# Zero-filling of the scatter-add copies in DRAM: when it starts during setup, and how it is issued during the first scatter pass

A Trainium2 kernel in raw Bass, reviewed for correctness before it was run.

## The reference

~~~python
import numpy as np
import jax
import jax.numpy as jnp
def _softmax(x, axis=-1):
    return jax.nn.softmax(x, axis=axis)
def _gelu(x):
    return jax.nn.gelu(x, approximate=True)
def _silu(x):
    return jax.nn.silu(x)
def _sigmoid(x):
    return jax.nn.sigmoid(x)
def _layernorm(x, axis=-1, eps=1e-05):
    m = jnp.mean(x, axis=axis, keepdims=True)
    v = jnp.var(x, axis=axis, keepdims=True)
    return (x - m) / jnp.sqrt(v + eps)
def _scatter_add(tgt, idx, src, axis=0):
    return tgt.at[idx].add(src)
def _segment_sum(src, seg, n):
    return jax.ops.segment_sum(src, seg, n)
kernel_name = 'mk_gnn_resnorm_d4_gnn_r16_47c2c6'
def setup_inputs(seed: int=0):
    np.random.seed(seed)
    _w = jnp.asarray
    def _rec_inputs():
        import jax
        import jax.numpy as jnp
        _gk = jax.random.key(seed)
        x = -0.0002117 + 1 * jax.random.normal(jax.random.fold_in(_gk, 1), (12500, 128), jnp.float32)
        src = jax.random.randint(jax.random.fold_in(_gk, 2), (200000,), 0, 12500, jnp.int32)
        dst = jax.random.randint(jax.random.fold_in(_gk, 3), (200000,), 0, 12500, jnp.int32)
        _o = jnp.argsort(dst, stable=True)
        src = src[_o]
        dst = dst[_o]
        edge_type_8 = jax.random.randint(jax.random.fold_in(_gk, 13), (200000,), 0, 8, jnp.int32)
        edge_weight = jax.random.uniform(jax.random.fold_in(_gk, 14), (200000,), jnp.float32, 0.0, 1)
        return (x, src, dst, edge_type_8, edge_weight)
    x, src, dst, edge_type_8, edge_weight = _rec_inputs()
    def _L0_gnn_setup():
        import jax, jax.numpy as jnp
        import numpy as np
        N_NODES = 12500
        N_EDGES = 400000
        NUM_CLASS = 128
        HIDDEN = 256
        def spmm(edge_row, edge_col, edge_val, m):
            gathered = edge_val[:, None] * m[edge_col]
            return jax.ops.segment_sum(gathered, edge_row, num_segments=N_NODES)
        key = jax.random.key(seed)
        k1, k2, k3, k4, k5, k6 = jax.random.split(key, 6)
        x = jax.random.normal(k1, (N_NODES, NUM_CLASS), dtype=jnp.float32)
        edge_row = jax.random.randint(k2, (N_EDGES,), 0, N_NODES, dtype=jnp.int32)
        edge_col = jax.random.randint(k3, (N_EDGES,), 0, N_NODES, dtype=jnp.int32)
        edge_val = jax.random.uniform(k4, (N_EDGES,), dtype=jnp.float32)
        W1 = jax.random.normal(k5, (NUM_CLASS, HIDDEN), dtype=jnp.float32) / np.sqrt(NUM_CLASS)
        W2 = jax.random.normal(k6, (HIDDEN, NUM_CLASS), dtype=jnp.float32) / np.sqrt(HIDDEN)
        return {'x': x, 'edge_row': edge_row, 'edge_col': edge_col, 'edge_val': edge_val, 'W1': W1, 'W2': W2}
    _L0_gnn_all = _L0_gnn_setup()
    _L0_gnn_in = {k: v for k, v in _L0_gnn_all.items() if k in ('W1', 'W2')}
    del _L0_gnn_all
    def _L1_gnn_setup():
        import jax, jax.numpy as jnp
        import numpy as np
        N_NODES = 6250
        N_EDGES = 37500
        IN_FEAT = 128
        OUT_FEAT = 128
        NUM_RELS = 8
        NUM_BASES = 4
        key = jax.random.key(seed)
        ks = jax.random.split(key, 8)
        h = jax.random.normal(ks[0], (N_NODES, IN_FEAT), dtype=jnp.float32)
        weight = jax.random.normal(ks[1], (NUM_BASES, IN_FEAT, OUT_FEAT), dtype=jnp.float32) * (1.0 / np.sqrt(IN_FEAT))
        w_comp = jax.random.normal(ks[2], (NUM_RELS, NUM_BASES), dtype=jnp.float32) * (1.0 / np.sqrt(NUM_BASES))
        root_weight = jax.random.normal(ks[3], (IN_FEAT, OUT_FEAT), dtype=jnp.float32) * (1.0 / np.sqrt(IN_FEAT))
        bias = jnp.zeros((OUT_FEAT,), dtype=jnp.float32)
        src = jax.random.randint(ks[4], (N_EDGES,), 0, N_NODES, dtype=jnp.int32)
        dst = jax.random.randint(ks[5], (N_EDGES,), 0, N_NODES, dtype=jnp.int32)
        rel_type = jax.random.randint(ks[6], (N_EDGES,), 0, NUM_RELS, dtype=jnp.int32)
        return {'h': h, 'weight': weight, 'w_comp': w_comp, 'root_weight': root_weight, 'bias': bias, 'src': src, 'dst': dst, 'rel_type': rel_type}
    _L1_gnn_all = _L1_gnn_setup()
    _L1_gnn_in = {k: v for k, v in _L1_gnn_all.items() if k in ('weight', 'w_comp', 'root_weight', 'bias')}
    del _L1_gnn_all
    def _L2_gnn_setup():
        import jax, jax.numpy as jnp
        import numpy as np
        SQRT_C = 1.0
        EPS = 1e-15
        MAX_TANH_ARG = 15.0
        def _artanh(x):
            x = jnp.clip(x, -1.0 + 1e-07, 1.0 - 1e-07)
            return jnp.arctanh(x)
        def logmap0(x):
            norm = jnp.maximum(jnp.linalg.norm(x, axis=-1, keepdims=True), EPS)
            return _artanh(SQRT_C * norm) * x / (SQRT_C * norm)
        def expmap0(u):
            norm = jnp.maximum(jnp.linalg.norm(u, axis=-1, keepdims=True), EPS)
            t = jnp.clip(SQRT_C * norm, -MAX_TANH_ARG, MAX_TANH_ARG)
            return jnp.tanh(t) * u / (SQRT_C * norm)
        key = jax.random.key(seed)
        kx, kw, ks, kd, ke = jax.random.split(key, 5)
        N, E, D = (6250, 100000, 128)
        x = 0.03 * jax.random.normal(kx, (N, D), dtype=jnp.float32)
        W = jax.random.normal(kw, (D, D), dtype=jnp.float32) / np.sqrt(D)
        b = jnp.zeros((D,), dtype=jnp.float32)
        edge_src = jax.random.randint(ks, (E,), 0, N, dtype=jnp.int64)
        edge_dst = jax.random.randint(kd, (E,), 0, N, dtype=jnp.int64)
        edge_w = jax.random.uniform(ke, (E,), dtype=jnp.float32) / 16.0
        return {'x': x, 'W': W, 'b': b, 'edge_src': edge_src, 'edge_dst': edge_dst, 'edge_w': edge_w}
    _L2_gnn_all = _L2_gnn_setup()
    _L2_gnn_in = {k: v for k, v in _L2_gnn_all.items() if k in ('W', 'b')}
    del _L2_gnn_all
    def _L3_gnn_setup():
        import jax, jax.numpy as jnp
        import numpy as np
        N_NODES = 6250
        N_EDGES = 100000
        F_IN = 128
        HEADS = 8
        C_HEAD = 16
        NEG_SLOPE = 0.2
        key = jax.random.key(seed)
        ks = jax.random.split(key, 5)
        x = jax.random.normal(ks[0], (N_NODES, F_IN), dtype=jnp.float32)
        edge_index = jax.random.randint(ks[1], (2, N_EDGES), 0, N_NODES, dtype=jnp.int64)
        W = jax.random.normal(ks[2], (F_IN, HEADS * C_HEAD), dtype=jnp.float32) * 0.05
        att_src = jax.random.normal(ks[3], (HEADS, C_HEAD), dtype=jnp.float32) * 0.1
        att_dst = jax.random.normal(ks[4], (HEADS, C_HEAD), dtype=jnp.float32) * 0.1
        bias = jnp.zeros((HEADS * C_HEAD,), dtype=jnp.float32)
        return {'x': x, 'edge_index': edge_index, 'W': W, 'att_src': att_src, 'att_dst': att_dst, 'bias': bias}
    _L3_gnn_all = _L3_gnn_setup()
    _L3_gnn_in = {k: v for k, v in _L3_gnn_all.items() if k in ('W', 'att_src', 'att_dst', 'bias')}
    del _L3_gnn_all
    return {'x': x, 'src': src, 'dst': dst, 'edge_type_8': edge_type_8, 'edge_weight': edge_weight, 'L0_gnn_W1': _L0_gnn_in['W1'], 'L0_gnn_W2': _L0_gnn_in['W2'], 'L1_gnn_weight': _L1_gnn_in['weight'], 'L1_gnn_w_comp': _L1_gnn_in['w_comp'], 'L1_gnn_root_weight': _L1_gnn_in['root_weight'], 'L1_gnn_bias': _L1_gnn_in['bias'], 'L2_gnn_W': _L2_gnn_in['W'], 'L2_gnn_b': _L2_gnn_in['b'], 'L3_gnn_W': _L3_gnn_in['W'], 'L3_gnn_att_src': _L3_gnn_in['att_src'], 'L3_gnn_att_dst': _L3_gnn_in['att_dst'], 'L3_gnn_bias': _L3_gnn_in['bias']}
def reference(x, src, dst, edge_type_8, edge_weight, L0_gnn_W1, L0_gnn_W2, L1_gnn_weight, L1_gnn_w_comp, L1_gnn_root_weight, L1_gnn_bias, L2_gnn_W, L2_gnn_b, L3_gnn_W, L3_gnn_att_src, L3_gnn_att_dst, L3_gnn_bias):
    import jax
    import jax.numpy as jnp
    def _L0_gnn_ref(x, edge_row, edge_col, edge_val, W1, W2):
        import jax, jax.numpy as jnp
        import numpy as np
        N_NODES = 12500
        N_EDGES = 400000
        NUM_CLASS = 128
        HIDDEN = 256
        def spmm(edge_row, edge_col, edge_val, m):
            gathered = edge_val[:, None] * m[edge_col]
            return jax.ops.segment_sum(gathered, edge_row, num_segments=N_NODES)
        h = spmm(edge_row, edge_col, edge_val, x @ W1)
        h = jax.nn.relu(h)
        out = spmm(edge_row, edge_col, edge_val, h @ W2)
        return out
    def _L1_gnn_ref(h, weight, w_comp, root_weight, bias, src, dst, rel_type):
        import jax, jax.numpy as jnp
        import numpy as np
        N_NODES = 6250
        N_EDGES = 37500
        IN_FEAT = 128
        OUT_FEAT = 128
        NUM_RELS = 8
        NUM_BASES = 4
        B, I, O = weight.shape
        R = w_comp.shape[0]
        W = (w_comp @ weight.reshape(B, I * O)).reshape(R, I, O)
        proj = jnp.einsum('ni,rio->nro', h, W)
        msg = proj[src, rel_type]
        agg = jax.ops.segment_sum(msg, dst, num_segments=h.shape[0])
        out = h @ root_weight + agg + bias
        return jax.nn.relu(out)
    def _L2_gnn_ref(x, W, b, edge_src, edge_dst, edge_w):
        import jax, jax.numpy as jnp
        import numpy as np
        SQRT_C = 1.0
        EPS = 1e-15
        MAX_TANH_ARG = 15.0
        def _artanh(x):
            x = jnp.clip(x, -1.0 + 1e-07, 1.0 - 1e-07)
            return jnp.arctanh(x)
        def logmap0(x):
            norm = jnp.maximum(jnp.linalg.norm(x, axis=-1, keepdims=True), EPS)
            return _artanh(SQRT_C * norm) * x / (SQRT_C * norm)
        def expmap0(u):
            norm = jnp.maximum(jnp.linalg.norm(u, axis=-1, keepdims=True), EPS)
            t = jnp.clip(SQRT_C * norm, -MAX_TANH_ARG, MAX_TANH_ARG)
            return jnp.tanh(t) * u / (SQRT_C * norm)
        N = x.shape[0]
        h = logmap0(x)
        h = h @ W + b
        msgs = edge_w[:, None] * h[edge_src]
        h = jax.ops.segment_sum(msgs, edge_dst, num_segments=N)
        h = jax.nn.relu(h)
        h = expmap0(h)
        h = jax.nn.relu(h)
        return h
    def _L3_gnn_ref(x, edge_index, W, att_src, att_dst, bias):
        import jax, jax.numpy as jnp
        import numpy as np
        N_NODES = 6250
        N_EDGES = 100000
        F_IN = 128
        HEADS = 8
        C_HEAD = 16
        NEG_SLOPE = 0.2
        N = x.shape[0]
        H, C = att_src.shape
        xp = (x @ W).reshape(N, H, C)
        a_src = jnp.einsum('nhc,hc->nh', xp, att_src)
        a_dst = jnp.einsum('nhc,hc->nh', xp, att_dst)
        src, dst = (edge_index[0], edge_index[1])
        e = jax.nn.leaky_relu(a_src[src] + a_dst[dst], NEG_SLOPE)
        m = jax.ops.segment_max(e, dst, num_segments=N)
        m = jnp.where(jnp.isfinite(m), m, jnp.zeros_like(m))
        ex = jnp.exp(e - m[dst])
        denom = jax.ops.segment_sum(ex, dst, num_segments=N)
        alpha = ex / (denom[dst] + 1e-16)
        msg = xp[src] * alpha[:, :, None]
        out = jax.ops.segment_sum(msg, dst, num_segments=N).reshape(N, H * C)
        return out + bias
    edge_index = jnp.stack([src, dst])
    x = _layernorm(x + _L0_gnn_ref(x, src, dst, edge_weight, L0_gnn_W1, L0_gnn_W2), axis=-1)
    x = _layernorm(x + _L1_gnn_ref(x, L1_gnn_weight, L1_gnn_w_comp, L1_gnn_root_weight, L1_gnn_bias, src, dst, edge_type_8), axis=-1)
    x = _layernorm(x + _L2_gnn_ref(x, L2_gnn_W, L2_gnn_b, src, dst, edge_weight), axis=-1)
    x = _layernorm(x + _L3_gnn_ref(x, edge_index, L3_gnn_W, L3_gnn_att_src, L3_gnn_att_dst, L3_gnn_bias), axis=-1)
    return x
_drawn_inputs = setup_inputs
def setup_inputs(seed=0):
    import zlib
    import numpy as np
    out = dict(_drawn_inputs(seed))
    spreads = {'L1_gnn_bias': (0.0, 0.349), 'L2_gnn_b': (0.0, 0.468), 'L3_gnn_bias': (0.0, 0.1)}
    factors = {'L3_gnn_att_src': 3.832, 'L3_gnn_att_dst': 8.0}
    for name, (base, spread) in spreads.items():
        noise = np.random.default_rng([zlib.crc32(name.encode()), seed]).standard_normal(out[name].shape)
        drawn = base * np.exp(spread * noise) if base else spread * noise
        out[name] = jnp.asarray(drawn.astype(out[name].dtype))
    for name, factor in factors.items():
        out[name] = (out[name] * factor).astype(out[name].dtype)
    return out
~~~

## The kernel before

This version passed the check below.

Parts that the change does not touch are left out, as marked.

~~~python
import numpy as np
from contextlib import ExitStack
import concourse.bass as bass
from concourse import mybir
F32 = mybir.dt.float32
I32 = mybir.dt.int32
BF16 = mybir.dt.bfloat16
ALU = mybir.AluOpType
ACT = mybir.ActivationFunctionType
AX = mybir.AxisListType
P = 128
N = 12500
E = 200000
D = 128
HID = 256
RELS, BASES = 8, 4
HEADS, CH = 8, 16
K = 8
GE = K * P
NG = -(-E // GE)
RING = 4
assert NG % RING == 0
CHUNKS = NG * K
EB = -(-CHUNKS // P)
EC = EB * P
FULL = E // P
REST = E - FULL * P
LAST_ROW = FULL - (EB - 1) * P
WIN = P
TILES = -(-N // P)
BT = 7
BW = BT * P
NB = TILES // BT
assert NB * BT == TILES and NB % 2 == 0
TAIL = N - (TILES - 1) * P
NPAD = (TILES + 1) * P
ROW5 = D + HEADS
COPIES = 4
assert K % COPIES == 0
PER_COPY = K // COPIES
TRASH = TILES * P
BIG = 1.0e30
EPS = 1e-5
NEG = 0.2
CLIP = float(np.float32(1.0 - 1e-7))
ME, DEN, STW = 0, 8, 16
AD = 32
AHEAD = 3
def gnn_kernel(nc, x, src, dst, edge_type_8, edge_weight, W1, W2, Vb, w_comp, root, bias1,
# ... lines 50 to 52 left out
    with ctx:
        def sb(name, shape, dt=F32):
            return ctx.enter_context(nc.sbuf_tensor(name, shape, dt))
        def sem(name):
            if name not in sems:
                sems[name] = ctx.enter_context(nc.semaphore(name))
            return sems[name]
        gcn_table = nc.dram_tensor("gcn_table", (NPAD, D), F32, kind="Internal").ap()
        rel_table = nc.dram_tensor("rel_table", (TILES * P * RELS, D), F32, kind="Internal").ap()
        hyp_table = nc.dram_tensor("hyp_table", (TILES * P, D), F32, kind="Internal").ap()
        att_table = nc.dram_tensor("att_table", (TILES * P, ROW5), F32, kind="Internal").ap()
        rows0 = nc.dram_tensor("rows0", (NPAD, D), F32, kind="Internal").ap()
        src_pad = nc.dram_tensor("src_pad", (NG * GE,), I32, kind="Internal").ap()
        dst_pad = nc.dram_tensor("dst_pad", (NG * GE,), I32, kind="Internal").ap()
        copies = [[nc.dram_tensor(f"copy{i}_{r}", (NPAD, D), F32, kind="Internal").ap()
                   for r in range(COPIES)] for i in range(2)]
        rows1 = nc.dram_tensor("rows1", (TILES * P, D), F32, kind="Internal").ap()
        rows2 = nc.dram_tensor("rows2", (TILES * P, D), F32, kind="Internal").ap()
        rows3 = nc.dram_tensor("rows3", (TILES * P, D), F32, kind="Internal").ap()
        acc = sb("acc", [P, NPAD])
        state = sb("state", [P, NPAD])
        ring = sb("ring", [P, RING, K, ROW5])
        idx = sb("idx", [P, RING, K], I32)
# ... lines 76 to 131 left out
        psum = ctx.enter_context(nc.psum_tensor("psum", [P, 8, 512], F32))
        def pblk(u):
            return psum[:, 2 * u:2 * u + 2, :].rearrange("p b c -> p (b c)")[:, 0:BW]
        def fence():
            nums = sorted(s.num for s in sems.values())
            assert nums == list(range(nums[0], nums[-1] + 1)), nums
            nc.all_engine_barrier(sems_to_clear=range(nums[0], nums[-1] + 1))
        class Chain:
            def __init__(self, eng, name):
                self.eng, self.sem, self.n = eng, sem(name), 0
                self.off = 0
            def __call__(self, ins):
                ins.then_inc(self.sem, 1)
                self.n += 1
                self.eng.wait_ge(self.sem, self.off + self.n)
            def mark(self, ins):
                ins.then_inc(self.sem, 1)
                self.n += 1
                return self.n
            def need(self, n):
                self.eng.wait_ge(self.sem, self.off + n)
            def loop(self, it, per):
                self.off, self.per, self.n = it * per, per, 0
            def end(self):
                assert self.n == self.per, (self.n, self.per)
        for name in ("load", "copied", "made", "fin", "dve", "pe", "act", "pool", "issued",
                     "slot", "staged", "g0", "g1", "g2", "g3", "selected", "added",
                     "h1", "h1r", "proj", "projused", "tstored0", "tstored1",
# ... lines 160 to 172 left out
        LISTS = ((RS, srcT), (R5, relT), (RD, dstT), (RW, wT), (R6, startT), (R7, lastT))
        QUARTERS = -(-EB // 4)
        with nc.Block() as block:
            @block.sync
            def _(sp):
                sp.wait_ge(sem("made"), 4)
                for i, a in ((RS, src), (RT, edge_type_8), (RD, dst), (RW, edge_weight)):
                    to = raw3(i) if i == RW else raw3(i).bitcast(I32)
                    sp.dma_start(to[:, 0:EB - 1, :],
                                 edges(a, 0, (EB - 1) * P).rearrange("(b r p) -> r b p", r=P, p=P)
                                 ).then_inc(sem("load"), 16)
                    sp.dma_start(to[0:LAST_ROW, EB - 1, :],
                                 edges(a, (EB - 1) * P, LAST_ROW).rearrange("(r p) -> r p", p=P)
                                 ).then_inc(sem("load"), 16)
                    sp.dma_start(to[LAST_ROW:LAST_ROW + 1, EB - 1, 0:REST],
                                 a[FULL * P:E].rearrange("(a n) -> a n", a=1)
                                 ).then_inc(sem("load"), 16)
                sp.dma_start(W1s[:, :], W1).then_inc(sem("copied"), 16)
                sp.dma_start(W2s[:, :, :], W2.rearrange("(h p) n -> p h n", p=P)).then_inc(sem("copied"), 16)
                sp.dma_start(Vs[:, :, :], Vb.rearrange("b i o -> i b o")).then_inc(sem("copied"), 16)
                sp.dma_start(comp[:, :], w_comp.rearrange("r b -> (r b)").partition_broadcast(P)
                             ).then_inc(sem("copied"), 16)
                sp.dma_start(root_s[:, :], root).then_inc(sem("copied"), 16)
                sp.dma_start(bias1_s[:, :], bias1.rearrange("(a n) -> a n", a=1)).then_inc(sem("copied"), 16)
                sp.dma_start(Whyp[:, :], W_hyp).then_inc(sem("copied"), 16)
                sp.dma_start(bhyp[:, :], b_hyp.partition_broadcast(P)).then_inc(sem("copied"), 16)
                sp.dma_start(Watt[:, 0:D], W_att).then_inc(sem("copied"), 16)
                sp.dma_start(bias3_s[:, :], bias3.partition_broadcast(P)).then_inc(sem("copied"), 16)
                for i, a in enumerate((att_src, att_dst)):
                    for h in range(HEADS):
                        sp.dma_start(attbd[h * CH:(h + 1) * CH, i * HEADS + h:i * HEADS + h + 1],
                                     a[h, :].rearrange("(c o) -> c o", o=1)
                                     ).then_inc(sem("copied"), 16)
            @block.scalar
            def _(act):
                pad = NG * GE - E
                padded = sem("stored0")
                for a, to in ((src, src_pad), (dst, dst_pad)):
                    act.dma_start(to[0:E].rearrange("(a n) -> a n", a=P // 2),
                                  a.rearrange("(a n) -> a n", a=P // 2)).then_inc(padded, 16)
                act.dma_start(rows0[0:N, :], x).then_inc(padded, 16)
                act.wait_ge(sem("act"), 1)
                act.dma_start(rows0[N:NPAD - P, :], acc[0:NPAD - P - N, 0:D]).then_inc(padded, 16)
                for table in (rows0, gcn_table):
                    act.dma_start(table[NPAD - P:NPAD, :], acc[:, 0:D]).then_inc(padded, 16)
                for to, i in ((src_pad, 0), (dst_pad, 1)):
                    act.dma_start(to[E:NG * GE].rearrange("(a n) -> a n", a=1),
                                  tout[0:1, i, 0:pad].bitcast(I32)).then_inc(padded, 16)
                for to in copies[0]:
                    act.dma_start(to.rearrange("(t p) f -> p t f", p=P),
                                  acc[:, :].rearrange("p (t f) -> p t f", f=D)).then_inc(padded, 16)
                act.wait_ge(padded, (8 + COPIES) * 16)
            @block.gpsimd
            def _(pool):
                c = Chain(pool, "pool")
                c(pool.iota(iota_row[:, :], pattern=[[1, WIN]], base=0, channel_multiplier=0,
                            allow_small_or_imprecise_dtypes=True))
                c(pool.iota(iota_col[:, :], pattern=[[0, 1]], base=0, channel_multiplier=1,
                            allow_small_or_imprecise_dtypes=True))
                c(pool.memset(ident[:, :], 0.0))
                c(pool.affine_select(out=ident[:, :], in_=ident[:, :], compare_op=ALU.not_equal,
                                     fill=1.0, base=0, pattern=[[-1, P]], channel_multiplier=1))
                c(pool.memset(first[:, :], 0.0))
                c(pool.memset(first[0:1, :], 1.0))
                c(pool.memset(ones[:, :], 1.0))
                c(pool.memset(lower[:, :], 0.0))
                c(pool.affine_select(out=lower[:, :], in_=lower[:, :], compare_op=ALU.is_ge,
                                     fill=1.0, base=0, pattern=[[1, P]], channel_multiplier=-1))
                pool.tensor_copy(ident_b[:, :], ident[:, :])
                pool.iota(trash[:, :], pattern=[[0, 1]], base=TRASH, channel_multiplier=1,
                          allow_small_or_imprecise_dtypes=True)
            @block.vector
            def _(dve):
                made = sem("made")
                nc.vector.memset(raw3(RS).bitcast(I32)[:, EB - 1, :], 0)
                nc.vector.memset(raw3(RT).bitcast(I32)[:, EB - 1, :], 0).then_inc(made, 1)
                nc.vector.memset(raw3(RD).bitcast(I32)[:, EB - 1, :], N).then_inc(made, 1)
                nc.vector.memset(raw3(RW)[:, EB - 1, :], 0.0).then_inc(made, 1)
                nc.vector.memset(attbd[:, :], 0.0).then_inc(made, 1)
                c = Chain(dve, "dve")
                nc.vector.memset(tout[0:1, 0, 0:NG * GE - E].bitcast(I32), 0)
                nc.vector.memset(tout[0:1, 1, 0:NG * GE - E].bitcast(I32), N)
                nc.vector.memset(acc[:, :], 0.0).then_inc(sem("act"), 1)
                nc.vector.memset(eps_t[:, :], EPS)
                dve.wait_ge(sem("load"), 12 * 16)
                c(nc.vector.tensor_copy(raw(R5), raw(RS).bitcast(I32)))
                c(nc.vector.tensor_copy(raw(R6), raw(RT).bitcast(I32)))
# ... lines 260 to 274 left out
                nc.vector.memset(sq[:, 0:1], 0.0).then_inc(sem("fin"), 1)
                for n, (i, to) in enumerate(LISTS):
                    for q in range(0, EB, 4):
                        m = min(4, EB - q)
                        s = n * QUARTERS + q // 4
                        dve.wait_ge(sem("pe"), s + 1)
                        c(nc.vector.tensor_copy(to[:, q * P:(q + m) * P], psum[:, s % 2, 0:m * P]))
                NL = len(LISTS) * QUARTERS
                dve.wait_ge(sem("pe"), NL + 1)
# ... lines 284 to 302 left out
                c(nc.vector.tensor_scalar(rounds[0:1, 1:2], slow[0:1, :], float(P - 1), 1.0,
                                          ALU.mult, ALU.add))
                dve.wait_ge(sem("copied"), 26 * 16)
                for r in range(RELS):
                    c(nc.vector.tensor_scalar(Wrel[:, r, :], Vs[:, 0, :], comp[:, r * BASES:r * BASES + 1],
# ... lines 308 to 318 left out
            def _(pe):
                pe.wait_ge(sem("pool"), 7)
                pe.wait_ge(sem("copied"), 26 * 16)
                pe.wait_ge(sem("fin"), 1)
                D0 = 13
                for n, (i, to) in enumerate(LISTS):
                    for q in range(0, EB, 4):
                        m = min(4, EB - q)
# ... lines 327 to 333 left out
                NL = len(LISTS) * QUARTERS
# ... lines 335 to 372 left out
        def start_rounds(positions=False, clear_acc=True):
            half = NPAD // 2
            with nc.Block() as block:
                if clear_acc:
                    @block.gpsimd
                    def _(pool):
                        pool.memset(acc[:, half:NPAD], 0.0)
                @block.vector
                def _(dve):
                    c = Chain(dve, "dve")
                    if clear_acc:
                        c(nc.vector.memset(acc[:, 0:half], 0.0))
                    c(nc.vector.memset(wround[:, :], 0.0))
                    if positions:
# ... lines 387 to 415 left out
        def gather_pass(table, list_T, weights):
            with nc.Block() as block:
# ... lines 418 to 424 left out
                def _(dve):
# ... lines 426 to 439 left out
                    with dve.Fori(0, NG // RING) as it:
                        for u in range(RING):
                            n = it * RING + u
                            select(n + 1, (u + 1) % 2)
                            b = dve.value_load(base_i[0:1, bass.ds(n, 1)], min_val=0, max_val=N)
                            dve.wait_ge(sem("slot"), n + RING + 1)
                            dve.wait_ge(sem("added"), n + 2)
                            win = acc[:, bass.ds(b, WIN)]
                            nc.vector.tensor_tensor(win, win, psum[:, u % 2, 0:WIN], ALU.add
                                                    ).then_inc(sem("added"), 1)
                @block.tensor
                def _(pe):
                    pe.sem_inc(sem("slot"), RING)
                    with pe.Fori(0, NG // RING) as it:
                        for u in range(RING):
                            n = it * RING + u
                            pe.wait_ge(sem(f"g{u}"), it * (16 * K) + 16 * K)
                            pe.wait_ge(sem("selected"), n + 1)
                            pe.wait_ge(sem("added"), n + 1)
                            for k in range(K):
                                last = nc.tensor.matmul(psum[:, u % 2, 0:WIN], ring[:, u, k, 0:D],
                                                        sel[:, u % 2, k, :], start=(k == 0),
                                                        stop=(k == K - 1))
                            last.then_inc(sem("slot"), 1)
            fence()
        def rounds_w():
            return nc.values_load(rounds[0:1, 0:1], min_val=1, max_val=TILES)
        def segment_sum(table, list_T, weights):
            start_rounds()
            with nc.Fori(0, rounds_w()):
                round_setup(WIN, False)
                gather_pass(table, list_T, weights)
        def rows_of(table, b):
            return table[bass.ds(b * BW, BW), :].rearrange("(t p) f -> p t f", p=P)
        def tiles(ap, f=D):
            return ap.rearrange("p (t f) -> p t f", f=f)
        def clear(parts, eng, done):
            for to in parts:
                eng.dma_start(to.rearrange("(t p) f -> p t f", p=P), tiles(acc[:, :])).then_inc(done, 16)
        dst_row = state[:, 0:2 * GE].rearrange("p (a n) -> p a n", a=2).bitcast(I32)
        src_row = state[:, 2 * GE:4 * GE].rearrange("p (a n) -> p a n", a=2).bitcast(I32)
        node_sel = state[:, 4 * GE:6 * GE].rearrange("p (a k e) -> p a k e", a=2, e=P)
        equal = state[:, 6 * GE:7 * GE].rearrange("p (k e) -> p k e", e=P)
        earlier = state[:, 7 * GE:8 * GE].rearrange("p (k e) -> p k e", e=P)
        msgs = state[:, 8 * GE:9 * GE]
        win_rows = state[:, 9 * GE:9 * GE + 2 * D].rearrange("p (a f) -> p a f", a=2)
        dups = state[:, 10 * GE:10 * GE + 2 * K].rearrange("p (a k) -> p a k", a=2)
        def scatter_pass(table, parts, later):
            with nc.Block() as block:
                @block.sync
                def _(sp):
                    with sp.Fori(0, NG // 2) as it:
                        for v in range(2):
                            n = it * 2 + v
                            b = sp.value_load(base_i[0:1, bass.ds(n, 1)], min_val=0, max_val=N)
                            sp.wait_ge(sem("scaled"), n + 1)
                            for to, a in ((dst_row, dst_pad), (src_row, src_pad)):
                                sp.dma_start(to[:, v, :], a[bass.ds(n * GE, GE)].partition_broadcast(P)
                                             ).then_inc(sem(f"xin{v}"), 16)
                            sp.dma_start(win_rows[:, v, :], table[bass.ds(b, WIN), :]
                                         ).then_inc(sem(f"xin{v}"), 16)
                @block.vector
                def _(dve):
                    dve.sem_inc(sem("selected"), 1)
                    c = Chain(dve, "dve")
                    with dve.Fori(0, NG // 2) as it:
                        c.loop(it, 12)
                        for v in range(2):
                            n = it * 2 + v
                            cols = bass.ds(n * K, K)
                            dve.wait_ge(sem(f"xin{v}"), it * 48 + 48)
                            nc.vector.tensor_scalar(node_sel[:, v, :, :],
# ... lines 512 to 523 left out
                                                      ALU.subtract))
                            c(nc.vector.scalar_tensor_tensor(out=dups[:, 1, :], in0=dups[:, 0, :],
                                                             scalar=0.0, in1=dups[:, 1, :],
                                                             op0=ALU.is_equal, op1=ALU.mult))
                            c(nc.vector.tensor_scalar(sidxT[:, cols], dups[:, 1, :], trash[:, :], None,
                                                      ALU.add))
                            nc.vector.tensor_tensor(sel[:, v, :, :], equal,
                                                    wT[:, cols].unsqueeze(2).to_broadcast([P, K, P]),
                                                    ALU.mult).then_inc(sem("selected"), 1)
                        c.end()
                @block.tensor
                def _(pe):
                    pe.sem_inc(sem("scaled"), 2)
                    with pe.Fori(0, NG // 2) as it:
                        for v in range(2):
                            n = it * 2 + v
                            pe.wait_ge(sem("selT"), n + 1)
                            pe.wait_ge(sem("msg"), n + 1)
                            for k in range(K):
                                last = nc.tensor.matmul(psum[:, k // 4, (k % 4) * P:(k % 4 + 1) * P],
                                                        node_sel[:, v, k, :], win_rows[:, v, :],
                                                        start=True, stop=True)
                            last.then_inc(sem("rowsT"), 1)
                            pe.wait_ge(sem("selected"), n + 2)
                            pe.wait_ge(sem("msg"), n + 2)
                            pe.wait_ge(sem("staged"), n + 1)
                            for k in range(K):
                                last = nc.tensor.matmul(psum[:, 2 + k // 4, (k % 4) * P:(k % 4 + 1) * P],
                                                        sel[:, v, k, :], msgs[:, k * P:(k + 1) * P],
                                                        start=True, stop=True)
                            last.then_inc(sem("scaled"), 1)
                @block.scalar
                def _(act):
                    clear(later, act, sem("load"))
                    act.sem_inc(sem("msg"), 1)
                    act.sem_inc(sem("staged"), 1)
                    with act.Fori(0, NG // RING) as it:
                        for u in range(RING):
                            n = it * RING + u
                            act.wait_ge(sem("rowsT"), n + 1)
                            act.wait_ge(sem("scaled"), n + 2)
                            nc.scalar.activation(msgs, psum[:, 0:2, :].rearrange("p b c -> p (b c)"),
                                                 ACT.Copy).then_inc(sem("msg"), 1)
                            act.wait_ge(sem("scaled"), n + 3)
                            act.wait_ge(sem("slot"), n + 1)
                            nc.scalar.activation(idx[:, u, :], sidxT[:, bass.ds(n * K, K)], ACT.Copy)
                            nc.scalar.activation(ring[:, u, :, 0:D],
                                                 psum[:, 2:4, :].rearrange("p b (k f) -> p (b k) f", f=D),
                                                 ACT.Copy).then_inc(sem("staged"), 1)
                    if later:
                        act.wait_ge(sem("load"), len(later) * 16)
                @block.gpsimd
                def _(pool):
                    def scatter(copy, rows, where):
                        pool.indirect_dma_start(
                            out=parts[copy], out_offset=bass.IndirectOffsetOnAxis(ap=where, axis=0),
                            in_=rows, in_offset=None, compute_op=ALU.add
                        ).then_inc(sem(f"g{copy}"), 16)
                    pool.tensor_copy(idx[:, 0, 0:1], trash[:, :]).then_inc(sem("pool"), 1)
                    pool.wait_ge(sem("pool"), 1)
                    for r in range(COPIES):
                        scatter(r, acc[:, 0:D], idx[:, 0, 0:1])
                    for r in range(COPIES):
                        pool.wait_ge(sem(f"g{r}"), 16)
                    pool.sem_inc(sem("slot"), RING - 1)
                    with pool.Fori(0, NG // RING) as it:
                        for u in range(RING):
                            n = it * RING + u
                            pool.wait_ge(sem("staged"), n + 2)
                            pool.sem_inc(sem("issued"), 1)
                            for k in range(K):
                                pool.wait_ge(sem(f"g{k % COPIES}"),
                                             it * (RING * PER_COPY * 16) +
                                             (u * PER_COPY + k // COPIES + 1) * 16)
                                pool.sem_inc(sem("slot" if k == K - 1 else "issued"), 1)
                                scatter(k % COPIES, ring[:, u, k, 0:D], idx[:, u, k:k + 1])
                    for r in range(COPIES):
                        pool.wait_ge(sem(f"g{r}"), (NG * PER_COPY + 1) * 16)
                    pool.dma_reset(range(sem("g0").num, sem("g3").num + 1))
            fence()
        def scatter_sum(table, parts, later=()):
            start_rounds(clear_acc=False)
            with nc.Fori(0, rounds_w()):
                round_setup(WIN, False)
                scatter_pass(table, parts, later)
        def sum_copies(parts, transposed):
            slot = state[:, 0:2 * COPIES * BW].rearrange("p (a r w) -> p a r w", a=2, r=COPIES)
            with nc.Block() as block:
                @block.sync
                def _(sp):
                    with sp.Fori(0, NB // 2) as it:
                        for u in range(2):
                            b = it * 2 + u
                            sp.wait_ge(sem("summed"), b + 1)
                            for r in range(COPIES):
                                sp.dma_start(tiles(slot[:, u, r, :]), rows_of(parts[r], b)
                                             ).then_inc(sem(f"xin{u}"), 16)
                @block.vector
                def _(dve):
                    dve.sem_inc(sem("summed"), 2)
                    c = Chain(dve, "dve")
                    with dve.Fori(0, NB // 2) as it:
                        c.loop(it, 2 * (COPIES - 2))
                        for u in range(2):
                            b = it * 2 + u
                            dve.wait_ge(sem(f"xin{u}"), it * (16 * COPIES) + 16 * COPIES)
                            if transposed:
                                dve.wait_ge(sem("rowsT"), b + 1)
                            to = stage[:, u, :] if transposed else acc[:, bass.ds(b * BW, BW)]
                            c(nc.vector.tensor_tensor(to, slot[:, u, 0, :], slot[:, u, 1, :], ALU.add))
                            for r in range(2, COPIES):
                                ins = nc.vector.tensor_tensor(to, to, slot[:, u, r, :], ALU.add)
                                if r < COPIES - 1:
                                    c(ins)
                            ins.then_inc(sem("summed"), 1)
                        c.end()
                if transposed:
# ... lines 641 to 653 left out
                    def _(act):
                        act.sem_inc(sem("staged"), 2)
                        with act.Fori(0, NB // 2) as it:
                            for u in range(2):
                                b = it * 2 + u
                                act.wait_ge(sem("rowsT"), b + 3)
                                nc.scalar.activation(acc[:, bass.ds(b * BW, BW)], pblk(u), ACT.Copy
                                                     ).then_inc(sem("staged"), 1)
            fence()
        def gcn_dense():
            with nc.Block() as block:
                @block.tensor
                def _(pe):
                    with pe.Fori(0, NB) as b:
                        pe.wait_ge(sem("h1r"), b + 1)
                        for h in range(2):
                            for o, w in ((0, 512), (512, BW - 512)):
                                last = nc.tensor.matmul(psum[:, 2 * h + o // 512, 0:w],
                                                        W1s[:, h * P:(h + 1) * P],
                                                        acc[:, bass.ds(b * BW + o, w)],
                                                        start=True, stop=True)
                        last.then_inc(sem("h1"), 1)
# ... lines 676 to 703 left out
                def _(sp):
                    sp.sem_inc(sem("tstored0"), 16)
                    sp.sem_inc(sem("tstored1"), 16)
                    with sp.Fori(0, NB // 2) as it:
                        for u in range(2):
                            b = it * 2 + u
                            sp.wait_ge(sem("projused"), b + 2)
                            sp.dma_start(rows_of(gcn_table, b), tiles(xT[:, u, :])
                                         ).then_inc(sem(f"tstored{u}"), 16)
                    sp.wait_ge(sem("tstored0"), NB // 2 * 16 + 16)
                    sp.wait_ge(sem("tstored1"), NB // 2 * 16 + 16)
            fence()
        def residual_norm(kind, res, store):
            with nc.Block() as block:
                @block.sync
                def _(sp):
                    sp.sem_inc(sem("stored0"), 16)
                    def load(b, u):
                        sp.wait_ge(sem("summed"), b + 1)
                        sp.dma_start(tiles(xblk[:, u, :]), rows_of(res, b)).then_inc(sem(f"xin{u}"), 16)
                    def keep(b):
                        sp.wait_ge(sem("normed"), b + 1)
                        if store is out and isinstance(b, int) and b == NB - 1:
                            fr = tiles(acc[:, b * BW:(b + 1) * BW])
                            sp.dma_start(out[b * BW:b * BW + BW - P, :].rearrange("(t p) f -> p t f", p=P),
                                         fr[:, 0:BT - 1, :]).then_inc(sem("stored0"), 16)
                            sp.dma_start(out[b * BW + BW - P:N, :], fr[0:TAIL, BT - 1, :]
                                         ).then_inc(sem("stored0"), 16)
                        else:
                            sp.dma_start(rows_of(store, b), tiles(acc[:, bass.ds(b * BW, BW)])
                                         ).then_inc(sem("stored0"), 16)
                    load(0, 0)
                    load(1, 1)
                    with sp.Fori(0, NB // 2 - 1) as it:
                        for u in range(2):
                            load(it * 2 + (u + 2), u)
                            keep(it * 2 + u)
                    keep(NB - 2)
# ... lines 742 to 744 left out
                def _(act):
                    with act.Fori(0, NB // 2) as it:
                        for u in range(2):
                            b = it * 2 + u
                            if kind not in ("gcn", "hyp"):
# ... lines 750 to 753 left out
                                if kind == "att":
                                    nc.scalar.activation(xT[0:STW, u, :], state[0:STW, cols], ACT.Copy)
                                nc.scalar.activation(stage[:, u, :], acc[:, cols], ACT.Copy
                                                     ).then_inc(sem("staged"), 1)
                            act.wait_ge(sem("var"), b + 1)
                            nc.scalar.activation(sd[:, u, :], mv[:, u, :, 1], ACT.Sqrt, bias=eps_t[:, :]
                                                 ).then_inc(sem("sdev"), 1)
                if kind not in ("gcn", "hyp"):
                    @block.tensor
                    def _(pe):
                        pe.sem_inc(sem("rowsT"), 2)
                        with pe.Fori(0, NB // 2) as it:
                            for u in range(2):
# ... lines 767 to 769 left out
                                for t in range(BT):
                                    to = pblk(u)[:, t * P:(t + 1) * P]
                                    tile = stage[:, u, t * P:(t + 1) * P]
                                    if kind == "rel":
                                        nc.tensor.matmul(to, tile, ident[:, :], start=True, stop=False)
                                        nc.tensor.matmul(to, xT[:, u, t * P:(t + 1) * P], root_s[:, :],
                                                         start=False, stop=False)
                                        last = nc.tensor.matmul(to, ones[0:1, :], bias1_s[:, :],
                                                                start=False, stop=True)
                                    else:
                                        last = nc.tensor.transpose(to, tile, ident[:, :])
                                    if kind == "att":
                                        last = nc.tensor.transpose(psum[:, 4 + u, t * STW:(t + 1) * STW],
# ... lines 783 to 786 left out
                def _(dve):
# ... lines 788 to 790 left out
                    with dve.Fori(0, NB // 2) as it:
                        c.loop(it, 2 * per)
                        for u in range(2):
# ... lines 794 to 796 left out
                            dve.wait_ge(sem(f"xin{u}"), it * 16 + 16)
                            blk = acc[:, bass.ds(b * BW, BW)]
                            tile = [acc[:, bass.ds(b * BW + t * P, P)] for t in range(BT)]
                            if kind == "gcn":
                                c(nc.vector.tensor_tensor(blk, blk, xblk[:, u, :], ALU.add))
# ... lines 802 to 824 left out
                            if kind == "att":
                                nc.vector.tensor_tensor(
                                    tiles(blk), tiles(blk),
                                    bias3_s[:, :].unsqueeze(1).to_broadcast([P, BT, D]), ALU.add
                                ).then_inc(sem("summed"), 1)
# ... lines 830 to 850 left out
        def project(kind):
            with nc.Block() as block:
                @block.scalar
                def _(act):
                    with act.Fori(0, NB // 2) as it:
                        for u in range(2):
                            b = it * 2 + u
                            cols = bass.ds(b * BW, BW)
                            act.wait_ge(sem("rowsT"), b + 1)
                            nc.scalar.activation(stage[:, u, :], acc[:, cols], ACT.Copy
                                                 ).then_inc(sem("staged"), 1)
                            if kind == "rel":
# ... lines 863 to 968 left out
                def _(sp):
                    sp.sem_inc(sem("tstored0"), 16)
                    sp.sem_inc(sem("tstored1"), 16)
                    with sp.Fori(0, NB // 2) as it:
                        for u in range(2):
                            b = it * 2 + u
                            if kind == "rel":
                                to = rel_table.rearrange("(n r) f -> n (r f)", r=RELS)
                                for t in range(BT):
                                    n = it * (2 * BT) + (u * BT + t)
# ... lines 979 to 1078 left out
        spots = {"flat": 0, "sq": 0}
        def buf(width, parts=P, where="flat", dt=F32):
            area = flat if where == "flat" else sq[:, :]
            words = width if dt == F32 else width // 2
# ... lines 1083 to 1114 left out
        def attention_pass():
            T_BANK, N_BANK, S_BANK, A_BANK, X_BANK, O_BANK, Y_BANK = 0, 1, 2, 4, 5, 6, 7
# ... lines 1117 to 1130 left out
            with nc.Block() as block:
# ... lines 1132 to 1209 left out
                def _(dve):
# ... lines 1211 to 1217 left out
                    def scan(n):
                        dve.wait_ge(sem("bstage"), n + 1)
                        nc.vector.tensor_tensor_scan(runmax, starts_T, sT, -BIG, ALU.add, ALU.max
                                                     ).then_inc(sem("runmax"), 1)
                    def split(x, parts, rest, done):
                        a = c.mark(nc.vector.tensor_copy(parts[0], x))
                        yield
# ... lines 1225 to 1231 left out
                        nc.vector.tensor_tensor(parts[2], rest, parts[1], ALU.subtract
                                                ).then_inc(sem(done), 1)
                        yield
                    def take_last(n):
# ... lines 1236 to 1477 left out
LAYERS = 4
NAMES = ("x", "src", "dst", "edge_type_8", "edge_weight", "L0_gnn_W1", "L0_gnn_W2", "L1_gnn_weight",
         "L1_gnn_w_comp", "L1_gnn_root_weight", "L1_gnn_bias", "L2_gnn_W", "L2_gnn_b", "L3_gnn_W",
         "L3_gnn_att_src", "L3_gnn_att_dst", "L3_gnn_bias")
def kernel(**inputs):
# ... lines 1483 to 1486 left out
    for name in NAMES:
        a = np.ascontiguousarray(inputs[name])
        arrays["in_" + name] = a
        args.append(nc.dram_tensor("in_" + name, a.shape, mybir.dt.from_np(a.dtype),
                                   kind="ExternalInput").ap())
    out = nc.dram_tensor("out", (N, D), F32, kind="ExternalOutput").ap()
# ... lines 1493 to 1495 left out
~~~

## The change

The GCN scatter-adds into four DRAM copies per layer, and those copies must be zeroed beforehand. During setup, the zeroing of `copies[0]` now waits until the edge lists and weights have landed, so the bulk writes do not compete with the loads that the vector and tensor engines wait for. During the first scatter pass, the zeroing of the next set of copies is cut into 256-row pieces. One piece per copy is issued on each trip of the scalar engine's loop, so the traffic spreads over the pass instead of arriving in one burst at its start.

~~~diff
--- before.py
+++ after.py
@@ -217,8 +217,10 @@
                     act.dma_start(table[NPAD - P:NPAD, :], acc[:, 0:D]).then_inc(padded, 16)
                 for to, i in ((src_pad, 0), (dst_pad, 1)):
                     act.dma_start(to[E:NG * GE].rearrange("(a n) -> a n", a=1),
                                   tout[0:1, i, 0:pad].bitcast(I32)).then_inc(padded, 16)
+                act.wait_ge(sem("load"), 12 * 16)
+                act.wait_ge(sem("copied"), 26 * 16)
                 for to in copies[0]:
                     act.dma_start(to.rearrange("(t p) f -> p t f", p=P),
                                   acc[:, :].rearrange("p (t f) -> p t f", f=D)).then_inc(padded, 16)
                 act.wait_ge(padded, (8 + COPIES) * 16)
@@ -472,11 +474,8 @@
         def rows_of(table, b):
             return table[bass.ds(b * BW, BW), :].rearrange("(t p) f -> p t f", p=P)
         def tiles(ap, f=D):
             return ap.rearrange("p (t f) -> p t f", f=f)
-        def clear(parts, eng, done):
-            for to in parts:
-                eng.dma_start(to.rearrange("(t p) f -> p t f", p=P), tiles(acc[:, :])).then_inc(done, 16)
         dst_row = state[:, 0:2 * GE].rearrange("p (a n) -> p a n", a=2).bitcast(I32)
         src_row = state[:, 2 * GE:4 * GE].rearrange("p (a n) -> p a n", a=2).bitcast(I32)
         node_sel = state[:, 4 * GE:6 * GE].rearrange("p (a k e) -> p a k e", a=2, e=P)
         equal = state[:, 6 * GE:7 * GE].rearrange("p (k e) -> p k e", e=P)
@@ -553,12 +552,19 @@
                                                         start=True, stop=True)
                             last.then_inc(sem("scaled"), 1)
                 @block.scalar
                 def _(act):
-                    clear(later, act, sem("load"))
                     act.sem_inc(sem("msg"), 1)
                     act.sem_inc(sem("staged"), 1)
+                    rows = 2 * P
+                    left = NPAD - NG // RING * rows
+                    assert 0 <= left <= P
+                    for to in later:
+                        act.dma_start(to[NPAD - left:NPAD, :], acc[0:left, 0:D]).then_inc(sem("load"), 16)
                     with act.Fori(0, NG // RING) as it:
+                        for to in later:
+                            act.dma_start(to[bass.ds(it * rows, rows), :].rearrange("(t p) f -> p t f", p=P),
+                                          tiles(acc[:, 0:2 * D])).then_inc(sem("load"), 16)
                         for u in range(RING):
                             n = it * RING + u
                             act.wait_ge(sem("rowsT"), n + 1)
                             act.wait_ge(sem("scaled"), n + 2)
@@ -570,9 +576,9 @@
                             nc.scalar.activation(ring[:, u, :, 0:D],
                                                  psum[:, 2:4, :].rearrange("p b (k f) -> p (b k) f", f=D),
                                                  ACT.Copy).then_inc(sem("staged"), 1)
                     if later:
-                        act.wait_ge(sem("load"), len(later) * 16)
+                        act.wait_ge(sem("load"), (NG // RING + 1) * len(later) * 16)
                 @block.gpsimd
                 def _(pool):
                     def scatter(copy, rows, where):
                         pool.indirect_dma_start(
~~~

## The check

The check is the build for the chip, then a run in the instruction-level simulator with its race detector on. The run must end, and the outputs must be finite and agree with the reference within bounds. The ways it can end:

A. it passes
B. a data race: two accesses to the same memory (SBUF, PSUM or DRAM) that nothing orders, a PSUM bank conflict among them
C. a semaphore race: a wait that different increments can meet, or an increment or clear that is not ordered with a wait and can change what the wait sees
D. deadlock or hang: instructions wait on each other for ever, whether the build finds the cycle, the simulator stops, or the run times out
E. NaN or inf turns up in an output or on the way
F. wrong values: finite, but they differ from the reference by more than the check allows
G. a read of memory that was never written or still holds another tile's data, or an access out of bounds
H. the build refuses the kernel: no space, an operand or instruction that the hardware rules do not allow, or a check of the builder such as low-precision accumulation
I. the chip stops the program with an error

## The review, before the run

**Coverage of the cleared rows.** `NG = 196`, so `NG // RING = 49`. `TILES = 98`, so `NPAD = 99 * 128 = 12672`. With `rows = 256` the loop covers 49 * 256 = 12544 rows, and `left = 128`. The assert `0 <= left <= P` holds at its upper edge. The DMA ahead of the loop writes rows 12544 to 12671 from `acc[0:128, 0:D]`. The last trip, `it = 48`, writes rows 12288 to 12543. Nothing is missed, overlapped or out of bounds.

**Shapes.** `to[bass.ds(it * rows, rows), :].rearrange("(t p) f -> p t f", p=P)` is [128, 2, 128]. `tiles(acc[:, 0:2 * D])` is also [128, 2, 128], float32 on both sides. A dynamic DRAM slice with this rearrange is already used through `rows_of`. The scalar queue already issues plain DMAs, and this one neither casts nor accumulates.

**The zero source.** The old `clear` read all of `acc`; the new code reads only its first 256 columns. `acc` is zeroed in setup, and `scatter_sum` calls `start_rounds(clear_acc=False)`. The visible work of `scatter_pass` writes `state` views, `sidxT`, `sel`, `idx` and `ring`, never `acc`. The pool's opening trash scatters only read `acc[:, 0:D]`. The source therefore stays zero for longer-lived reads too.

**`load` in the scatter pass.** Each tensor in `later` gets one DMA before the loop and 49 inside it, each adding 16. The wait is `(NG // RING + 1) * len(later) * 16`, or 50 * 16 per tensor. That is the full total, so no subset of completions can meet it. With four copies it is 3200, below the 6288 already waited for on `g0` to `g3`. The wait comes before `fence()`, so the clear of `load` and the next pass over these copies are ordered after every write. If the round loop runs again, `load` starts at zero and the same zeros are written again. With `later=()` no DMA is issued and the wait is skipped.

**Conflict with the scatter.** The pool adds into `parts`, while the scalar queue writes `later`. These appear to be the two sets in `copies`, though the call sites are left out. The old code also wrote `later` concurrently with the scatters, so moving those writes later inside the same block adds no new pair of accesses.

**Setup waits.** The sync engine issues 4 * 3 = 12 DMAs on `load`, and 10 + 16 = 26 on `copied`. These match the new `12 * 16` and `26 * 16`, and the same thresholds already stand on the vector engine, `26 * 16` on the tensor engine too. The sync engine waits only for `made >= 4`, which the vector engine reaches with four memsets and no prior wait. No visible wait leads back to the scalar engine, so no cycle forms. `padded` still counts 8 + 4 DMAs against `(8 + COPIES) * 16`.

**Later reads of `acc` in setup.** The copies now read `acc` after the loads have landed. A later write of `acc` in the same block would conflict, but it would have been unordered against the earlier version's DMAs as well, and that version passed with the detector on.

**Progress of the scalar loop.** The added DMAs carry no waits, and nothing in the loop waits on `load`. The existing `rowsT`, `scaled`, `slot`, `msg` and `staged` counts are untouched. At most a few hundred small transfers join the queue over the whole pass.

**Numerics.** No arithmetic changes; the copies start from the same zeros.

**Least trusted place.** Removing `clear` would break the build if a hidden line still called it. Its only visible call is the one that was replaced. The other point is register use for a dynamic DMA address in the scalar loop, which the sync engine's four-copy loop in `sum_copies` already does in similar number.

Chances: A 93%, B 2%, C 1%, D 1%, E 0.5%, F 0.5%, G 0.5%, H 1%, I 0.5%.

Forecast: A.

## The result

The version passed the check.

## Which parts matter

Each of these was run through the same check:

- the change without its part at lines 221 to 221 (from `for to in copies[0]:`) of the kernel before: passed the check
- the change without its part at lines 574 to 574 (from `act.wait_ge(sem("load"), len(later) * 16)`) of the kernel before: failed with a semaphore race ("SemaphoreRace: Activation (I-1146) waits for semaphore $100 load >= 64, which can be met by Activation (I-826) (incremented it to 16), Activation (I-827) (incremented it to 32), Activation (I-828) (incremented it to 48), Activation (I-829) (incremented it to 64) and also by Activation (I-841) (incremented it to 3152), Activation (I-842) (incremented it to 3168), Activation (I-843) (incremented it to 3184), Activation (I-844) (incremented it to 3200): on hardware the wait may pass after either.")

## Why

**The final wait on `load`.** This line carries the change. The scalar engine now starts one DMA per tensor in `later` before its loop and one per tensor on each of `NG // RING = 49` trips. Each adds 16, so four tensors bring `load` to 50 * 4 * 16 = 3200.

The new line `act.wait_ge(sem("load"), (NG // RING + 1) * len(later) * 16)` asks for exactly that total. Only one state meets it: every clearing DMA has landed.

The run with this part left out decides the point. With `len(later) * 16` kept, the detector reported that the wait for `load >= 64` can be met by four increments to 16, 32, 48 and 64, and also by four to 3152 through 3200. The first four match the DMAs ahead of the loop. The last four match the last trip, because 64 + 48 * 64 = 3136 and 3136 + 16 = 3152.

The message also confirms that `later` holds four tensors and that `load` started this pass at zero.

The stale wait would not have covered the last clears. `fence()` clears the semaphores, and `sum_copies`, whose call is left out, writes `acc`, the source of the zeros. The detector stopped at the wait, so the values that would follow were not run.

**Coverage of the rows.** `NPAD = 99 * 128 = 12672`. The loop covers 49 * 256 = 12544 rows and `left` is 128. The line `act.dma_start(to[NPAD - left:NPAD, :], acc[0:left, 0:D])` covers the rest.

Those last 128 rows begin at `TRASH = TILES * P = 12544`, where the scatter sends entries it must discard. `sum_copies` reads only the first `NB * BW = 12544` rows. Without that DMA, the next layer's accumulating scatter could meet rows that nothing had written. Not run.

**The source of zeros.** The new DMAs read `acc[:, 0:2 * D]` throughout the pass, instead of being issued once at its start. As far as the code is shown, this holds because `acc` is zeroed in setup, `scatter_sum` calls `start_rounds(clear_acc=False)`, which skips the memsets of `acc`, and the visible code of `scatter_pass` never writes `acc`. A window sum into `acc` in this pass, as `gather_pass` does, could have put nonzero data in the copies. Not run.

**Writes beside the scatter.** The pool accumulates into `parts` while the scalar queue writes `later`. The call sites are left out, but the pass with the race detector on fits two disjoint sets. The scatters and the clears could already overlap in the version before.

**Passes that clear nothing, and repeated rounds.** With `later=()` both DMA loops are empty and `if later:` skips the wait. If the round loop runs again, `fence()` has cleared `load` and the same zeros are written again. How many rounds the inputs need is not shown.

**The setup waits.** The sync engine issues 12 DMAs on `load` and 26 on `copied`, which match `12 * 16` and `26 * 16`. It waits only for `made`, which the vector engine raises without waiting, so the scalar engine's new waits can be met.

The run without these two lines also passed. They are not needed to pass the check, and their effect on timing is not shown.

**Not settled.** Removing the `clear` helper and splitting the DMAs were not run on their own. No timing is shown, so whether the spreading or the delayed start saves time is open.

## On a chip

The pass does not show how up to 200 clearing DMAs queued on the scalar engine share the DMA engines with the pool's scatters, nor whether the kernel runs faster; nothing shown measures either. The wait itself should carry over, by the Trainium skill's "DMA: Bandwidth & Descriptors": when several DMAs share a semaphore, intermediate counts do not say which bytes have landed, and this wait asks for the full total.

## The review in hindsight

The review was right, and the step that decided it was the count on `load`: "50 * 16 per tensor", followed by "That is the full total, so no subset of completions can meet it." The run with the old wait kept failed on that very line, and the tool's message ends at 3200, the figure the review gave for four copies.

The review also counted 12 and 26 DMAs behind the setup waits and found no cycle. The run without those waits passed as well, so the check saw no hazard that they added or removed.

Its caution about the call sites, "These appear to be the two sets in `copies`", was fair for lines that are left out. It closed the point by noting that the earlier version already overlapped the same accesses. The review did not observe that the 128 remaining rows are the `TRASH` rows, but its coverage count was complete without that.

## What to carry to other kernels

When one DMA per buffer is split into one per loop trip, recount every wait on its semaphore. A wait for all of these DMAs, where nothing else increments the semaphore, needs the DMAs before the loop plus trips times DMAs per trip, times 16. A threshold left at the old count can be met by the first few completions, and here the detector reported that as a semaphore race. Check as well that the pieces and the remainder add up to the whole buffer, and that the source stays unchanged for the longer time it is read.
